# A change to a kernel

A Trainium2 kernel in raw Bass. Each change is traced through the code before it is run; then its result is given, and at the end why.

## The inputs

From the reference program:

~~~python
kernel_name = 'mk_adj_ffn_d4_adj_r2_6a4dfa'
~~~

The reference program's inputs, by name, type and shape:

~~~text
x: float32 [64, 128, 128]
adj: float32 [64, 128, 128]
L0_gnn_w_se: float32 [3, 128]
L0_gnn_b_se: float32 [3]
L0_gnn_conv1_w: float32 [128, 128, 1]
L0_gnn_bn1_g: float32 [128]
L0_gnn_bn1_b: float32 [128]
L0_gnn_bn1_m: float32 [128]
L0_gnn_bn1_v: float32 [128]
L0_gnn_conv2_w: float32 [128, 128, 17]
L0_gnn_bn2_g: float32 [128]
L0_gnn_bn2_b: float32 [128]
L0_gnn_bn2_m: float32 [128]
L0_gnn_bn2_v: float32 [128]
L0_gnn_w_msg: float32 [128, 128]
L0_gnn_b_msg: float32 [128]
L0_gnn_w_ih: float32 [384, 256]
L0_gnn_b_ih: float32 [384]
L0_gnn_w_hh: float32 [384, 128]
L0_gnn_b_hh: float32 [384]
L0_ffn_Wg: float32 [128, 8]
L0_ffn_bg: float32 [8]
L0_ffn_W1: float32 [8, 128, 256]
L0_ffn_b1: float32 [8, 256]
L0_ffn_W2: float32 [8, 256, 128]
L0_ffn_b2: float32 [8, 128]
L1_gnn_W_w: float32 [128, 128]
L1_gnn_W_b: float32 [128]
L1_gnn_A: float32 [128, 128]
L1_gnn_gate_w: float32 [1, 256]
L1_gnn_gate_b: float32 [1]
L1_ffn_router_w1: float32 [128, 64]
L1_ffn_router_b1: float32 [64]
L1_ffn_router_w2: float32 [64, 6]
L1_ffn_router_b2: float32 [6]
L1_ffn_expert_w1: float32 [6, 128, 128]
L1_ffn_expert_b1: float32 [6, 128]
L1_ffn_expert_w2: float32 [6, 128, 128]
L1_ffn_expert_b2: float32 [6, 128]
L1_ffn_expert_w3: float32 [6, 128, 128]
L1_ffn_expert_b3: float32 [6, 128]
L2_gnn_Wv: float32 [128, 128]
L2_gnn_bv: float32 [128]
L2_gnn_Wk: float32 [128, 128]
L2_gnn_bk: float32 [128]
L2_gnn_Wq: float32 [128, 128]
L2_gnn_bq: float32 [128]
L2_gnn_Wo: float32 [128, 128]
L2_gnn_bo: float32 [128]
L2_ffn_Wq_pk: float32 [128, 1024]
L2_ffn_pk_keys: float32 [2, 128, 8, 64]
L2_ffn_Wq: float32 [128, 1024]
L2_ffn_keys_table: float32 [131072, 128]
L2_ffn_values_table: float32 [131072, 128]
L2_ffn_Wo: float32 [1024, 128]
L3_gnn_eps: float32 [1]
L3_gnn_W1: float32 [128, 256]
L3_gnn_b1: float32 [256]
L3_gnn_W2: float32 [256, 128]
L3_gnn_b2: float32 [128]
L3_ffn_Wr: float32 [128, 8]
L3_ffn_br: float32 [8]
L3_ffn_ln_g: float32 [8, 128]
L3_ffn_ln_b: float32 [8, 128]
L3_ffn_W1: float32 [8, 128, 512]
L3_ffn_b1: float32 [8, 512]
L3_ffn_W2: float32 [8, 512, 128]
L3_ffn_b2: float32 [8, 128]
~~~

## The kernel

This version passes the check below. Parts that the changes do not touch are left out, as marked.

~~~python
from contextlib import ExitStack
import concourse.bass as bass
from concourse import mybir
F32 = mybir.dt.float32
U32 = mybir.dt.uint32
ALU = mybir.AluOpType
ACT = mybir.ActivationFunctionType
AXX = mybir.AxisListType.X
P = 128
B = 64
GRAPHS = 4
T = GRAPHS * P
GROUPS = B // GRAPHS
TAPS = 17
PAD = TAPS // 2
HEADS = 8
TOPK = 16
NUM_KEYS = 128
NUM_KV = NUM_KEYS ** 2
DK = 64
RING = 24
PER_TILE = HEADS * TOPK
NEG = 9.0e15
LOW = -3.0e38
PACE = 0.8
EPS = 1e-5
HALF = TOPK // 2
CAND_RECTS = [(0, 1, 0, 16), (1, 1, 0, 8), (2, 1, 0, 5), (3, 1, 0, 4), (4, 1, 0, 3), (5, 3, 0, 2), (8, 8, 0, 1)]
CODE_RECTS = [(0, 1, 0, 8), (1, 1, 0, 4), (2, 2, 0, 2), (4, 4, 0, 1),
              (0, 1, 8, 8), (1, 1, 4, 4), (2, 1, 2, 3), (3, 1, 2, 2), (4, 1, 1, 2), (5, 3, 1, 1), (8, 8, 0, 1)]
def pairs_of(rects):
    return [(i, j) for i0, ni, j0, nj in rects for i in range(i0, i0 + ni) for j in range(j0, j0 + nj)]
CAND = len(pairs_of(CAND_RECTS))
CAND_HALF = len([1 for i, j in pairs_of(CAND_RECTS) if (i + 1) * (j + 1) <= HALF])
CODE = 2 * NUM_KV
WEIGHTS = [("c1", P), ("c2", TAPS * P), ("wse", 3), ("wmsg", P), ("wih", 6 * P), ("whh", 3 * P),
# ... lines 37 to 40 left out
COLS = [("bn1", 4), ("bn2", 4), ("bih", 3), ("bhh", 3), ("bse", 1), ("f0b1", 16), ("g1b", 1), ("f1rb1", 1),
        ("f1b1", 6), ("f1b2", 6), ("g2bk", 1), ("g2bq", 1), ("g3eps", 1), ("g3b1", 2), ("lng", 8), ("lnb", 8),
        ("f3b1", 32), ("gateb", 1), ("gatew", 256), ("rank", CAND)]
ROWS = [("bmsg", P), ("bg", 8), ("g1b", P), ("rb2", 6), ("bv", P), ("bo", P), ("g3b2", P), ("br", 8)]
def offsets(parts):
    at, out = 0, {}
    for name, n in parts:
        out[name] = (at, n)
        at += n
    return out, at
class Steps:
    def __init__(self, sem, names):
        self.sem = sem
        self.value = {n: k + 1 for k, n in enumerate(names)}
        self.count = len(names)
    def at(self, name, turn=0):
        return self.value[name] + turn * self.count
def build(nc, x_d, adj_d, table_d, wbig_d, cols_d, rows_d, b2_d, out_d):
# ... lines 59 to 61 left out
    with ExitStack() as ctx:
        def sb(name, shape, dt=F32):
            return ctx.enter_context(nc.sbuf_tensor(name, shape, dt))[:]
        w_first = woff["f0wg"][0]
        weights_in = ctx.enter_context(nc.semaphore("weights_in"))
        sems = []
        def sem(name):
            sems.append(ctx.enter_context(nc.semaphore(name)))
            return sems[-1]
        wbig = sb("wbig", [P, wn])
        cols = sb("cols", [P, cn])
        b2 = sb("b2", [8, 3 * P])
        ident = sb("ident", [P, P])
        causal = sb("causal", [P, P])
        iota8 = sb("iota8", [P, 8])
        head_base = sb("head_base", [P, HEADS])
        ones = sb("ones", [P, P])
        rows = sb("rows", [1, rn])
        eps_col = sb("eps_col", [P, 1])
        bn_scale = sb("bn_scale", [P, 2])
        bn_shift = sb("bn_shift", [P, 2])
        gru_bias = sb("gru_bias", [P, 2])
        eps1 = sb("eps1", [P, 1])
        def W(name, a=0, n=None):
            o, size = woff[name]
            return wbig[:, o + a:o + (size if n is None else a + n)]
        def C(name, k=0, n=1):
            return cols[:, coff[name][0] + k:coff[name][0] + k + n]
        def R(name):
            o, n = roff[name]
            return rows[:, o:o + n]
        x_cur = sb("x_cur", [P, T])
        x_mid = sb("x_mid", [P, T])
        x_old = sb("x_old", [P, T])
        adj_row = sb("adj_row", [P, T])
        adjT = sb("adjT", [P, T])
        adjT_mid = sb("adjT_mid", [P, T])
        adjT_old = sb("adjT_old", [P, T])
        xn = sb("xn", [P, T])
# ... lines 101 to 108 left out
        std = sb("std", [P, GRAPHS])
        rstd = sb("rstd", [P, GRAPHS])
        tmps = sb("tmps", [P, 7 * T])
        tmp = [tmps[:, k * T:(k + 1) * T] for k in range(7)]
        h1pad = sb("h1pad", [P, GRAPHS, P + 2 * PAD])
        sml = [sb(f"sml{k}", [P, GRAPHS, 8]) for k in range(5)]
        idx8 = sb("idx8", [P, GRAPHS, 8], U32)
        col4 = [sb(f"col4{k}", [P, GRAPHS]) for k in range(4)]
        expert_wT = sb("expert_wT", [8, T])
        coord, coord_sq, sq_row, coord_m2 = tmp[5][0:3, :], tmp[4][0:3, :], tmp[6][0:1, :], expert_wT[0:3, :]
        simb = sb("simb", [P, 2, 8, P])
        simr = tmps[:, 2 * T:4 * T].rearrange("p (u k) -> p u k", u=8)
        score = sb("score", [P, GRAPHS, 2, HEADS, TOPK])
        place = sb("place", [P, GRAPHS, 2, HEADS, TOPK], U32)
        placef = place.bitcast(F32)
        cand, code = (tmp[k][:, 0:HEADS * CAND].rearrange("p (h c) -> p h c", h=HEADS) for k in (4, 5))
        fscore, pos, posf, fidx = (tmp[6][:, k * PER_TILE:(k + 1) * PER_TILE].rearrange("p (h k) -> p h k", h=HEADS)
                                   for k in range(4))
        pos = pos.bitcast(U32)
        wsum = sb("wsum", [P, 2 * HEADS])
        simb_flat = simb.rearrange("p a b c -> p (a b c)")
        at_look = HEADS // 2 * HALF * CAND
        look_best = simb_flat[:, 0:HEADS * HALF * CAND_HALF].rearrange("p (h k c) -> p h k c", h=HEADS, k=HALF)
        look_rest = simb_flat[:, 0:at_look].rearrange("p (h k c) -> p h k c", h=HEADS // 2, k=HALF)
        candr = simb_flat[:, at_look:at_look + HEADS * CAND].rearrange("p (h c) -> p h c", h=HEADS)
        at_q = sb("at_q", [P, T])
        at_k = sb("at_k", [P, T])
        at_s = sb("at_s", [P, T])
        at_max = sb("at_max", [P, HEADS])
        at_sum = sb("at_sum", [P, HEADS])
        xq_last = sb("xq_last", [P, P])
        ps = [ctx.enter_context(nc.psum_tensor(f"ps{k}", [P, 512], F32))[:] for k in range(8)]
        setup_in = sem("setup_in")
        setup_pool = sem("setup_pool")
        x_in = sem("x_in")
        adj_in = sem("adj_in")
        x_out = sem("x_out")
        dve_chain = sem("dve_chain")
        act_chain = sem("act_chain")
        ring_full = [sem(f"ring_full{k}") for k in range(RING)]
        sums_done = sem("sums_done")
        def steps(stage, pe, act, dve):
            return tuple(Steps(sem(f"{stage}_{e}"), n) for e, n in (("pe", pe), ("act", act), ("dve", dve)))
        LN_P, LN_A, LN_D = ["xnT"], ["std", "xnT"], ["var", "xn"]
        G0 = steps("l0gnn", ["adjT", *LN_P, "h1", "s", "sq", "conv", "dist", "msg", "nmp", "gh", "r", "z", "gi", "o"],
                   ["adjT", *LN_A, "h1", "s", "sq", "xconv", "exp", "msg", "nmp", "r", "z", "n"],
                   [*LN_D, "s2", "conv", "A", "pre_n", "o", "x"])
        def blocks_of(experts, blocks):
            return [(e, b) for e in range(experts) for b in range(blocks)]
        def moe_steps(stage, route_pe, route_act, route_dve, experts, blocks, layers):
            ks = blocks_of(experts, blocks)
            normed = stage == "l3ffn"
            pe = [("route", r) for r in route_pe] + ["wT", "b"]
            pe += pe_order(ks) if layers == 2 else pe_order_3layers(experts)
            act = [("route", r) for r in route_act] + ["wT"]
            act += [("act", *k) for k in ks] if layers == 2 else act_order_3layers(experts)
            dve = [("route", r) for r in route_dve] + ["w"] + [("xe", 0), ("xe", 1)] * normed + ["b"]
            dve += dve_order(experts, normed)
            return steps(stage, [*LN_P, *pe], [*LN_A, *act], [*LN_D, *dve])
        def pe_order(ks):
            out = []
            for n in range(len(ks) + 1):
                if n < len(ks):
                    out.append(("h", *ks[n]))
                if n >= 1:
                    out.append(("acc", *ks[n - 1]))
            return out
        def pe_order_3layers(experts):
            out = []
            for n in range(experts + 2):
                if n < experts:
                    out.append(("h1", n))
                if 1 <= n <= experts:
                    out.append(("h2", n - 1))
                if n >= 2:
                    out.append(("acc", n - 2, 0))
            return out
        def act_order_3layers(experts):
            out = []
            for n in range(experts + 1):
                if n < experts:
                    out.append(("act1", n))
                if n >= 1:
                    out.append(("act", n - 1, 0))
            return out
        def dve_order(experts, normed):
            out = []
            for e in range(experts):
                out += [x_of(e, experts)] + [("xe", e + 2)] * (normed and e + 2 < experts)
            return out
        def x_of(e, experts):
            return ("x", e) if e < experts - 1 else "x"
        F0 = moe_steps("l0ffn", ["gate"], [], [], 8, 2, 2)
        F1 = moe_steps("l1ffn", ["rh", "gate"], ["rh", "exp", "exp2"], ["max", "gap"], 6, 1, 3)
        F3 = moe_steps("l3ffn", ["gate", "xn2T"], ["exp", "std2", "xn2T"], ["max", "var2", "xn2"], 8, 4, 2)
        G1 = steps("l1gnn", [*LN_P, "hT", "h", "hA", "e", "hp"], [*LN_A, "hT", "h", "hA", "exp", "hp", "coeff"],
                   [*LN_D, "e", "att", "logit", "x"])
        G2 = steps("l2gnn", [*LN_P, "v", "q", "k", "s", "pT", "oT", "y"], [*LN_A, "v", "q", "k", "exp", "pT", "oT"],
                   [*LN_D, "s", "p", "x"])
        blk = range(8)
        PK = steps("search", [*LN_P, *[n for b in blk for n in (("q", b), ("sim", b, 0), ("sim", b, 1))]],
                   [*LN_A, *[n for b in blk for n in (("q", b), ("sim", b))]],
                   [*LN_D, *[("top", b) for b in blk], "num"])
        EARLY = steps("early", [], ["w"], [(n, g) for g in (0, 1) for n in ("gap", "idx")])
        LATE = steps("late", [], [("w", 2), ("w", 3)], [(n, g) for g in (2, 3) for n in ("gap", "idx")])
        AT = steps("attend", ["q0", "q1", "k0", "k1", "s0", "s1", "pT0", "pT1", "o0", "o1", "y"],
                   ["q0", "q1", "k0", "k1", "e0", "e1", "pT0", "pT1", "o0", "o1"],
                   ["s0", "s1", "p0", "p1", "x"])
        G3 = steps("l3gnn", [*LN_P, "agg", "h0", "h1", "y"], [*LN_A, "h0", "h1"], [*LN_D, "h", "x"])
        def v4(ap):
            return ap.rearrange("p (g d) -> p g d", g=GRAPHS)
        def tok(ap, g):
            return ap[:, g * P:(g + 1) * P]
        class Chain:
            def __init__(self, eng, s):
                self.eng, self.sem, self.n = eng, s, 0
            def link(self, ins):
                ins.then_inc(self.sem, 1)
                self.n += 1
                self.eng.wait_ge(self.sem, self.n)
        def ln_dve(dve, ch, S, x, out, fill):
            Pe, A, D = S
            for g in range(GRAPHS):
                ins = nc.vector.bn_stats(bn_st[:, g, :], tok(x, g))
            ch.link(ins)
            for g in range(GRAPHS):
                ins = nc.vector.bn_aggr(bn_mv[:, g, :], bn_st[:, g, :])
            ins.then_inc(D.sem, 1)
            fill(4)
            dve.wait_ge(A.sem, A.at("std"))
            ch.link(nc.vector.reciprocal(rstd, std))
            for g in range(GRAPHS):
                ins = nc.vector.tensor_scalar(tok(out, g), tok(x, g), bn_mv[:, g, 0:1], rstd[:, g:g + 1],
                                              ALU.subtract, ALU.mult)
            ins.then_inc(D.sem, 1)
            dve.wait_ge(D.sem, D.at("xn"))
        def ln_act(act, S, var="var"):
            Pe, A, D = S
            act.wait_ge(D.sem, D.at(var))
            nc.scalar.activation(std, bn_mv[:, :, 1], ACT.Sqrt, bias=eps_col[:, 0:1]).then_inc(A.sem, 1)
        def xnT_act(act, S, to=xnT):
            Pe, A, D = S
            act.wait_ge(Pe.sem, Pe.at("xnT"))
            nc.scalar.copy(to, ps[0]).then_inc(A.sem, 1)
        def ln_pe(pe, S):
            Pe, A, D = S
            pe.wait_ge(D.sem, D.at("xn"))
            for g in range(GRAPHS):
                ins = nc.tensor.transpose(tok(ps[0], g), tok(xn, g), ident)
            ins.then_inc(Pe.sem, 1)
        def mm(out, lhsT, rhs, start, stop):
            return nc.tensor.matmul(out, lhsT, rhs, start=start, stop=stop, skip_group_check=True)
        def bias_row(out, row, n):
            return mm(out, ones[0:1, :], row.unsqueeze(1).to_broadcast([1, GRAPHS, n]), True, False)
        def chunk(ap, k, n=P):
            return ap[:, k * n:(k + 1) * n]
        def l0gnn_pe(pe):
            Pe, A, D = G0
            pe.wait_ge(adj_in, 16)
            for g in range(GRAPHS):
                ins = nc.tensor.transpose(tok(ps[1], g), tok(adj_row, g), ident)
            ins.then_inc(Pe.sem, 1)
            ln_pe(pe, G0)
            pe.wait_ge(A.sem, A.at("xnT"))
            mm(ps[1], W("c1"), xnT, True, True).then_inc(Pe.sem, 1)
            mm(ps[3][0:3, :], W("wse"), xnT, True, True).then_inc(Pe.sem, 1)
            pe.wait_ge(D.sem, D.at("s2"))
            mm(ps[4][0:1, :], ones[0:3, 0:1], coord_sq, True, True).then_inc(Pe.sem, 1)
            pe.wait_ge(A.sem, A.at("h1"))
            for k in range(TAPS):
                ins = mm(ps[2], chunk(W("c2"), k), h1pad[:, :, k:k + P], k == 0, k == TAPS - 1)
            ins.then_inc(Pe.sem, 1)
            pe.wait_ge(A.sem, A.at("sq"))
            for g in range(GRAPHS):
                mm(tok(ps[0], g), tok(sq_row, g), ones[0:1, :], True, False)
                mm(tok(ps[0], g), ones[0:1, :], tok(sq_row, g), False, False)
                ins = mm(tok(ps[0], g), tok(coord_m2, g), tok(coord, g), False, True)
            ins.then_inc(Pe.sem, 1)
            bias_row(ps[1], R("bmsg"), P)
            for g in range(GRAPHS):
                ins = mm(tok(ps[1], g), tok(xnT, g), W("wmsg"), False, g == GRAPHS - 1)
            ins.then_inc(Pe.sem, 1)
            pe.wait_ge(D.sem, D.at("A"))
            pe.wait_ge(A.sem, A.at("msg"))
            for g in range(GRAPHS):
                ins = mm(tok(ps[3], g), tok(tmp[2], g), tok(tmp[1], g), True, True)
            ins.then_inc(Pe.sem, 1)
            mm(ps[4], chunk(W("whh"), 2), xnT, True, True).then_inc(Pe.sem, 1)
            pe.wait_ge(A.sem, A.at("nmp"))
            for k, bank in enumerate((0, 1, 2)):
                mm(ps[bank], chunk(W("wih"), k), tmp[0], True, False)
# ... lines 300 to 303 left out
            pe.wait_ge(D.sem, D.at("o"))
            for g in range(GRAPHS):
                ins = nc.tensor.transpose(tok(ps[3], g), tok(tmp[4], g), ident)
            ins.then_inc(Pe.sem, 1)
        def l0gnn_act(act, ch):
            Pe, A, D = G0
            act.wait_ge(Pe.sem, Pe.at("adjT"))
            nc.scalar.copy(adjT, ps[1]).then_inc(A.sem, 1)
            ln_act(act, G0)
            xnT_act(act, G0)
            act.wait_ge(Pe.sem, Pe.at("h1"))
            nc.scalar.activation(h1pad[:, :, PAD:PAD + P], v4(ps[1]), ACT.Relu, bias=bn_shift[:, 0:1],
                                 scale=bn_scale[:, 0:1]).then_inc(A.sem, 1)
            act.wait_ge(Pe.sem, Pe.at("s"))
            nc.scalar.activation(coord, ps[3][0:3, :], ACT.Identity, bias=C("bse")[0:3, :]).then_inc(A.sem, 1)
            act.wait_ge(Pe.sem, Pe.at("sq"))
            nc.scalar.copy(sq_row, ps[4][0:1, :]).then_inc(A.sem, 1)
            act.wait_ge(D.sem, D.at("conv"))
            nc.scalar.activation(tmp[0], tmp[0], ACT.Relu, bias=bn_shift[:, 1:2]).then_inc(A.sem, 1)
            act.wait_ge(Pe.sem, Pe.at("dist"))
            nc.scalar.activation(tmp[1], ps[0], ACT.Exp, scale=-1.0).then_inc(A.sem, 1)
            act.wait_ge(Pe.sem, Pe.at("msg"))
            nc.scalar.activation(tmp[2], ps[1], ACT.Relu).then_inc(A.sem, 1)
            act.wait_ge(Pe.sem, Pe.at("nmp"))
            nc.scalar.copy(tmp[3], ps[3]).then_inc(A.sem, 1)
            for k, name in enumerate("rz"):
                act.wait_ge(Pe.sem, Pe.at(name))
                nc.scalar.activation(tmp[4 + k], ps[k], ACT.Sigmoid, bias=gru_bias[:, k:k + 1])\
                    .then_inc(A.sem, 1)
            act.wait_ge(D.sem, D.at("pre_n"))
            nc.scalar.activation(tmp[6], tmp[6], ACT.Tanh, bias=C("bih", 2)).then_inc(A.sem, 1)
        def l0gnn_dve(dve, ch, fill):
            Pe, A, D = G0
            dve.wait_ge(x_in, 16)
            ln_dve(dve, ch, G0, x_cur, xn, fill)
            fill(6)
            dve.wait_ge(A.sem, A.at("s"))
            nc.vector.tensor_scalar(coord_m2, coord, -2.0, None, ALU.mult)
            nc.vector.tensor_tensor(coord_sq, coord, coord, ALU.mult).then_inc(D.sem, 1)
            fill(18)
            dve.wait_ge(Pe.sem, Pe.at("conv"))
            nc.vector.scalar_tensor_tensor(tmp[0], ps[2], bn_scale[:, 1:2], xnT, ALU.mult, ALU.add)\
                .then_inc(D.sem, 1)
            fill(9)
            dve.wait_ge(A.sem, A.at("exp"))
            nc.vector.tensor_tensor(tmp[1], tmp[1], adjT, ALU.mult).then_inc(D.sem, 1)
            fill(12)
            dve.wait_ge(A.sem, A.at("r"))
            dve.wait_ge(Pe.sem, Pe.at("gh"))
            ch.link(nc.vector.scalar_tensor_tensor(tmp[6], ps[4], C("bhh", 2), tmp[4], ALU.add, ALU.mult))
            dve.wait_ge(Pe.sem, Pe.at("gi"))
            nc.vector.tensor_tensor(tmp[6], ps[2], tmp[6], ALU.add).then_inc(D.sem, 1)
            fill(10)
            dve.wait_ge(A.sem, A.at("n"))
# ... lines 358 to 364 left out
        def gate_pe(w, n, row):
            mm(ps[1][:, 0:GRAPHS * n], ones[0:1, :], row.unsqueeze(1).to_broadcast([1, GRAPHS, n]), True, False)
            for g in range(GRAPHS):
                ins = mm(ps[1][:, g * n:(g + 1) * n], w(g)[0], w(g)[1], False, g == GRAPHS - 1)
            return ins
        def wT_pe(pe, S):
            Pe, A, D = S
            pe.wait_ge(D.sem, D.at("w"))
            for g in range(GRAPHS):
                ins = nc.tensor.transpose(tok(ps[2][0:8, :], g), sml[4][:, g, :], ident)
            ins.then_inc(Pe.sem, 1)
            pe.wait_ge(A.sem, A.at("wT"))
        def wT_act(act, S):
            Pe, A, D = S
            act.wait_ge(Pe.sem, Pe.at("wT"))
            nc.scalar.copy(expert_wT, ps[2][0:8, :]).then_inc(A.sem, 1)
        def bias_pe(pe, S, which, experts):
            Pe, A, D = S
            for g in range(GRAPHS):
                ins = mm(tok(ps[4], g), tok(expert_wT[0:experts, :], g), b2[0:experts, which * P:(which + 1) * P],
                         True, True)
            ins.then_inc(Pe.sem, 1)
        def acc_pe(pe, S, e, b, blocks, hidden, w2, experts):
            Pe, A, D = S
            pe.wait_ge(A.sem, A.at(("act", e, b)))
            if b == 0 and e >= 2:
                pe.wait_ge(D.sem, D.at(x_of(e - 2, experts)))
            for g in range(GRAPHS):
                ins = mm(tok(ps[2 + e % 2], g), tok(hidden, g), w2, b == 0 and g == 0, b == blocks - 1)
            ins.then_inc(Pe.sem, 1)
        def experts_pe(pe, S, experts, blocks, w1, w2, hidden, rhs):
            Pe, A, D = S
            ks = blocks_of(experts, blocks)
            for kind, e, b in pe_order(ks):
# ... lines 399 to 406 left out
                else:
                    acc_pe(pe, S, e, b, blocks, hidden[n % 3], chunk(w2, n), experts)
        def experts_act(act, S, experts, blocks, bias, hidden, some=None):
            Pe, A, D = S
            ks = blocks_of(experts, blocks)
            for n, (e, b) in enumerate(ks):
                if some is not None and e not in some:
                    continue
                act.wait_ge(Pe.sem, Pe.at(("h", e, b)))
                if n >= 3:
                    act.wait_ge(Pe.sem, Pe.at(("acc", *ks[n - 3])))
                nc.scalar.activation(hidden[n % 3], ps[n % 2], ACT.Gelu, bias=C(bias, n)).then_inc(A.sem, 1)
        def expert_dve(dve, S, e, experts, blocks, x, xe=None, xT=None):
            Pe, A, D = S
# ... lines 421 to 431 left out
        def expert_in_dve(dve, S, e, blocks, xe, xT):
            Pe, A, D = S
            if e >= 2:
                dve.wait_ge(Pe.sem, Pe.at(("h", e - 2, blocks - 1)))
            nc.vector.tensor_scalar(xe[e % 2], xT, C("lng", e), C("lnb", e), ALU.mult, ALU.add)\
                .then_inc(D.sem, 1)
        def top2_dve(dve, ch, scores):
            for g in range(GRAPHS):
                ins = nc.vector.max(sml[1][:, g, :], scores[:, g, :])
            ch.link(ins)
            for g in range(GRAPHS):
                ins = nc.vector.max_index(idx8[:, g, :], sml[1][:, g, :], scores[:, g, :])
            ch.link(ins)
            ch.link(nc.vector.tensor_copy(sml[4], idx8))
            it = iota8.unsqueeze(1).to_broadcast([P, GRAPHS, 8])
            nc.vector.tensor_tensor(sml[2], sml[4][:, :, 0:1].to_broadcast([P, GRAPHS, 8]), it, ALU.is_equal)
            ch.link(nc.vector.tensor_tensor(sml[3], sml[4][:, :, 1:2].to_broadcast([P, GRAPHS, 8]), it, ALU.is_equal))
        def b8(ap):
            return ap.unsqueeze(2).to_broadcast([P, GRAPHS, 8])
        def l0ffn_pe(pe):
            Pe, A, D = F0
            ln_pe(pe, F0)
            pe.wait_ge(A.sem, A.at("xnT"))
            gate_pe(lambda g: (tok(xnT, g), W("f0wg")), 8, R("bg")).then_inc(Pe.sem, 1)
            wT_pe(pe, F0)
            bias_pe(pe, F0, 0, 8)
            experts_pe(pe, F0, 8, 2, W("f0w1"), W("f0w2"), tmp, None)
        def l0ffn_act(act, ch, late):
            ln_act(act, F0)
            xnT_act(act, F0)
            wT_act(act, F0)
            experts_act(act, F0, 8, 2, "f0b1", tmp)
            if late:
                weights_act(act, LATE, 2)
        def l0ffn_dve(dve, ch, fill, late):
            Pe, A, D = F0
            ln_dve(dve, ch, F0, x_cur, xn, fill)
# ... lines 469 to 472 left out
            nc.vector.tensor_tensor(sml[4], sml[2], sml[3], ALU.add).then_inc(D.sem, 1)
            if late:
                def experts_step(s):
                    if s == 0:
                        fill(4)
                    for e in (2 * s, 2 * s + 1):
                        expert_dve(dve, F0, e, 8, 2, x_cur)
                lookup_dve(dve, ch, fill, 2, LATE, experts_step)
                weights_dve(dve, ch, LATE, 2, 1)
            else:
                for e in range(8):
                    expert_dve(dve, F0, e, 8, 2, x_cur)
            dve.wait_ge(D.sem, D.at("x"))
        def l1ffn_pe(pe):
# ... lines 487 to 494 left out
            for item in pe_order_3layers(6):
# ... lines 496 to 505 left out
                else:
                    acc_pe(pe, F1, e, 0, 1, tmp[e % 2], chunk(W("f1w3"), e), 6)
        def l1ffn_act(act, ch, late):
            Pe, A, D = F1
            ln_act(act, F1)
# ... lines 511 to 519 left out
            for item in act_order_3layers(6):
                e = item[1]
                if item[0] == "act1":
                    act.wait_ge(Pe.sem, Pe.at(("h1", e)))
                    if e >= 2:
                        act.wait_ge(Pe.sem, Pe.at(("h2", e - 2)))
                    nc.scalar.activation(tmp[2 + e % 2], ps[0], ACT.Relu, bias=C("f1b1", e)).then_inc(A.sem, 1)
                else:
                    act.wait_ge(Pe.sem, Pe.at(("h2", e)))
                    if e >= 2:
                        act.wait_ge(Pe.sem, Pe.at(("acc", e - 2, 0)))
                    nc.scalar.activation(tmp[e % 2], ps[1], ACT.Relu, bias=C("f1b2", e)).then_inc(A.sem, 1)
            if late:
                weights_act(act, LATE, 3)
        def softmax6_dve(dve, ch, S, n, bank):
            Pe, A, D = S
            lg = bank[:, 0:GRAPHS * n].rearrange("p (g e) -> p g e", g=GRAPHS)
            nc.vector.memset(sml[0], -1.0)
            ch.link(nc.vector.tensor_reduce(col4[0], lg, AXX, ALU.max))
            nc.vector.tensor_tensor(sml[1][:, :, 0:n], lg, col4[0].unsqueeze(2).to_broadcast([P, GRAPHS, n]),
                                    ALU.subtract).then_inc(D.sem, 1)
            dve.wait_ge(A.sem, A.at(("route", "exp")))
            ch.link(nc.vector.tensor_reduce(col4[1], sml[1][:, :, 0:n], AXX, ALU.add))
            ch.link(nc.vector.reciprocal(col4[2], col4[1]))
            ch.link(nc.vector.tensor_tensor(sml[0][:, :, 0:n], sml[1][:, :, 0:n],
                                            col4[2].unsqueeze(2).to_broadcast([P, GRAPHS, n]), ALU.mult))
        def l1ffn_dve(dve, ch, fill, late):
            Pe, A, D = F1
            ln_dve(dve, ch, F1, x_cur, xn, fill)
# ... lines 549 to 561 left out
                def experts_step(s):
                    if s == 0:
                        fill(10)
                    for e in ((0, 1), (2, 3), (4,), (5,))[s]:
                        expert_dve(dve, F1, e, 6, 1, x_cur)
# ... lines 567 to 573 left out
        def l3route_pe(pe):
            Pe, A, D = F3
            ln_pe(pe, F3)
            pe.wait_ge(A.sem, A.at("xnT"))
            gate_pe(lambda g: (tok(l3T, g), W("f3wr")), 8, R("br")).then_inc(Pe.sem, 1)
            pe.wait_ge(D.sem, D.at(("route", "xn2")))
            for g in range(GRAPHS):
                ins = nc.tensor.transpose(tok(ps[3], g), tok(tmp[5], g), ident)
            ins.then_inc(Pe.sem, 1)
            wT_pe(pe, F3)
        def l3experts_pe(pe):
            bias_pe(pe, F3, 2, 8)
            experts_pe(pe, F3, 8, 4, W("f3w1"), W("f3w2"), l3_hidden, l3_in)
        def l3route_act(act, ch):
            Pe, A, D = F3
            ln_act(act, F3)
            xnT_act(act, F3, l3T)
            act.wait_ge(D.sem, D.at(("route", "max")))
            nc.scalar.activation(sml[1], sml[1], ACT.Exp).then_inc(A.sem, 1)
            act.wait_ge(D.sem, D.at(("route", "var2")))
            nc.scalar.activation(std, bn_mv[:, :, 1], ACT.Sqrt, bias=eps_col[:, 0:1]).then_inc(A.sem, 1)
            act.wait_ge(Pe.sem, Pe.at(("route", "xn2T")))
            nc.scalar.copy(l3T, ps[3]).then_inc(A.sem, 1)
            wT_act(act, F3)
        def l3experts_act(act, some=None):
            experts_act(act, F3, 8, 4, "f3b1", l3_hidden, some)
# ... lines 600 to 631 left out
        def l3expert_dve(dve, e):
            expert_dve(dve, F3, e, 8, 4, x_old, l3_in, l3T)
        def l3experts_dve(dve, ch, fill):
            for e in range(8):
                fill(6.8)
                l3expert_dve(dve, e)
# ... lines 638 to 657 left out
        def l1gnn_act(act, ch):
# ... lines 659 to 661 left out
            act.wait_ge(Pe.sem, Pe.at("hT"))
            nc.scalar.activation(tmp[0], ps[1], ACT.Identity, bias=C("g1b")).then_inc(A.sem, 1)
            act.wait_ge(Pe.sem, Pe.at("h"))
            nc.scalar.copy(tmp[1], ps[2]).then_inc(A.sem, 1)
# ... lines 666 to 674 left out
            act.wait_ge(D.sem, D.at("logit"))
            nc.scalar.activation(col4[3], col4[2], ACT.Sigmoid, bias=C("gateb")).then_inc(A.sem, 1)
        def l1gnn_dve(dve, ch, fill):
            Pe, A, D = G1
# ... lines 679 to 687 left out
            fill(7)
            dve.wait_ge(A.sem, A.at("exp"))
            ch.link(nc.vector.reciprocal(col4[2], col4[1]))
            for g in range(GRAPHS):
# ... lines 692 to 738 left out
        def l2gnn_act(act, ch):
# ... lines 740 to 744 left out
            act.wait_ge(Pe.sem, Pe.at("q"))
            nc.scalar.activation(tmp[1], ps[2], ACT.Relu, bias=C("g2bq")).then_inc(A.sem, 1)
            act.wait_ge(Pe.sem, Pe.at("k"))
            nc.scalar.activation(tmp[2], ps[3], ACT.Relu, bias=C("g2bk")).then_inc(A.sem, 1)
            act.wait_ge(D.sem, D.at("s"))
            for g in range(GRAPHS):
# ... lines 751 to 757 left out
        def l2gnn_dve(dve, ch, fill):
# ... lines 759 to 767 left out
            fill(6)
            dve.wait_ge(A.sem, A.at("exp"))
            ch.link(nc.vector.reciprocal(col4[2], col4[1]))
            nc.vector.tensor_tensor(v4(tmp[3]), v4(tmp[3]), col4[2].unsqueeze(2).to_broadcast([P, GRAPHS, P]),
# ... lines 772 to 781 left out
            def queries(b):
                if b >= 2:
                    pe.wait_ge(A.sem, A.at(("q", b - 2)))
                mm(ps[b % 2], chunk(W("pkq"), b), xnT, True, True).then_inc(Pe.sem, 1)
# ... lines 786 to 810 left out
        def weights_act(act, S, g, graphs=1):
            Pe, A, D = S
            act.wait_ge(D.sem, D.at(("gap", g)))
            w = wgt_cur[:, (g + 1 - graphs) * PER_TILE:(g + 1) * PER_TILE]
            nc.scalar.activation(w, w, ACT.Exp).then_inc(A.sem, 1)
        def early_act(act, tail):
            if tail:
                l3experts_act(act)
            weights_act(act, EARLY, 1, 2)
# ... lines 820 to 847 left out
        def sums_of_pairs(dst, rects, a, c):
            o = 0
            for i, ni, j, nj in rects:
                ins = nc.vector.tensor_tensor(dst[:, :, o:o + ni * nj].rearrange("p h (i j) -> p h i j", i=ni),
                                              a[:, :, i:i + ni].unsqueeze(3).to_broadcast([P, HEADS, ni, nj]),
                                              c[:, :, j:j + nj].unsqueeze(2).to_broadcast([P, HEADS, ni, nj]),
                                              ALU.add)
                o += ni * nj
            return ins
        def lookup_dve(dve, ch, fill, g, S, between=lambda s: None):
# ... lines 858 to 897 left out
        def weights_dve(dve, ch, S, g, graphs):
            Pe, A, D = S
            w = wgt_cur[:, (g + 1 - graphs) * PER_TILE:(g + 1) * PER_TILE].rearrange("p (h k) -> p h k", k=TOPK)
            total = wsum[:, 0:graphs * HEADS]
            dve.wait_ge(A.sem, A.at("w" if graphs == 2 else ("w", g)))
            ch.link(nc.vector.tensor_reduce(total, w, AXX, ALU.add))
            ch.link(nc.vector.reciprocal(total, total))
            ch.link(nc.vector.tensor_tensor(w, w, total.unsqueeze(2).to_broadcast([P, graphs * HEADS, TOPK]), ALU.mult))
# ... lines 906 to 914 left out
                def experts_step(s):
                    if tail:
                        fill(1)
                        l3expert_dve(dve, 4 * g + s)
                lookup_dve(dve, ch, fill, g, EARLY, experts_step)
            weights_dve(dve, ch, EARLY, 1, 2)
        def late_act(act, ch):
            for g in (2, 3):
                weights_act(act, LATE, g)
        def late_dve(dve, ch, fill):
            for g in (2, 3):
                lookup_dve(dve, ch, fill, g, LATE)
                weights_dve(dve, ch, LATE, g, 1)
        def gather_pool(pool):
            for n in range(GRAPHS * PER_TILE):
                t, k, h = n // PER_TILE, n % PER_TILE // HEADS, n % HEADS
                if n % PER_TILE == 0 and t >= 2:
                    pool.wait_ge(LATE[2].sem, LATE[2].at(("idx", t)))
                if n >= RING:
                    pool.wait_ge(sums_done, n - RING + 1)
# ... lines 935 to 998 left out
        def attend_act(act, turn):
# ... lines 1000 to 1006 left out
            for f in range(2):
                w = at_buf[f][2]
                act.wait_ge(D.sem, D.at(f"s{f}", turn))
                for j in range(4):
                    h = 4 * f + j
                    ins = nc.scalar.activation(chunk(w, j), chunk(w, j), ACT.Exp, bias=at_max[:, h:h + 1],
                                               accum_out=at_sum[:, h:h + 1])
                ins.then_inc(A.sem, 1)
# ... lines 1015 to 1041 left out
        def l3gnn_pe(pe):
# ... lines 1043 to 1050 left out
            bias_row(ps[4], R("g3b2"), P)
            pe.wait_ge(A.sem, A.at("h1"))
            for g in range(GRAPHS):
                for b in range(2):
# ... lines 1055 to 1057 left out
        def l3gnn_act(act, ch):
            Pe, A, D = G3
            ln_act(act, G3)
            xnT_act(act, G3)
            for b in range(2):
                act.wait_ge(Pe.sem, Pe.at(f"h{b}"))
                nc.scalar.activation(tmp[1 + b], ps[2 + b], ACT.Relu, bias=C("g3b1", b)).then_inc(A.sem, 1)
        def l3gnn_dve(dve, ch, fill):
            Pe, A, D = G3
            ln_dve(dve, ch, G3, x_old, xn, fill)
            fill(3)
            dve.wait_ge(A.sem, A.at("xnT"))
            dve.wait_ge(Pe.sem, Pe.at("agg"))
            nc.vector.scalar_tensor_tensor(tmp[0], xnT, eps1[:, 0:1], ps[1], ALU.mult, ALU.add)\
                .then_inc(D.sem, 1)
            fill(14)
            dve.wait_ge(Pe.sem, Pe.at("y"))
            nc.vector.tensor_tensor(x_old, x_old, ps[4], ALU.add).then_inc(D.sem, 1)
            dve.wait_ge(D.sem, D.at("x"))
        with nc.Block() as block:
            @block.sync
            def _(sp):
                sp.dma_start(cols, cols_d).then_inc(setup_in, 16)
                sp.dma_start(rows, rows_d).then_inc(setup_in, 16)
                sp.dma_start(b2, b2_d).then_inc(setup_in, 16)
                sp.dma_start(wbig[:, 0:w_first], wbig_d[:, 0:w_first]).then_inc(setup_in, 16)
                sp.wait_ge(setup_in, 64)
# ... lines 1085 to 1091 left out
                pool.affine_select(out=causal, in_=causal, compare_op=ALU.is_ge, fill=LOW, base=0,
                                   pattern=[[-1, P]], channel_multiplier=1)
                pool.iota(iota8, [[1, 8]], base=0, channel_multiplier=0, allow_small_or_imprecise_dtypes=True)
                pool.iota(head_base, [[1, HEADS]], base=0, channel_multiplier=0,
                          allow_small_or_imprecise_dtypes=True)
                pool.memset(ones, 1.0)
                pool.memset(eps_col, EPS)
                pool.memset(h1pad, 0.0).then_inc(setup_pool, 1)
            @block.vector
            def _(dve):
                ch = Chain(dve, dve_chain)
                dve.wait_ge(setup_in, 64)
                dve.wait_ge(setup_pool, 2)
                ch.link(nc.vector.tensor_scalar(head_base, head_base, float(NUM_KV), None, ALU.mult))
                ch.link(nc.vector.tensor_scalar(eps1, C("g3eps"), 1.0, None, ALU.add))
                nc.vector.tensor_tensor(gru_bias, C("bih", 0, 2), C("bhh", 0, 2), ALU.add)
                dve.wait_ge(act_chain, 1)
                ch.link(nc.vector.reciprocal(bn_scale, bn_scale))
                for k, name in enumerate(("bn1", "bn2")):
                    s, d = bn_scale[:, k:k + 1], bn_shift[:, k:k + 1]
                    ch.link(nc.vector.tensor_tensor(s, s, C(name, 0), ALU.mult))
                    ch.link(nc.vector.tensor_tensor(d, s, C(name, 2), ALU.mult))
                    ch.link(nc.vector.tensor_tensor(d, C(name, 1), d, ALU.subtract))
            @block.scalar
            def _(act):
                act.wait_ge(setup_in, 64)
                act.wait_ge(setup_pool, 2)
                nc.scalar.activation(bn_scale[:, 0:1], C("bn1", 3), ACT.Sqrt, bias=eps_col[:, 0:1])
                nc.scalar.activation(bn_scale[:, 1:2], C("bn2", 3), ACT.Sqrt, bias=eps_col[:, 0:1])\
                    .then_inc(act_chain, 1)
        nums = [s.num for s in sems]
        assert max(nums) - min(nums) + 1 == len(nums)
        all_sems = range(min(nums), max(nums) + 1)
        nc.all_engine_barrier(sems_to_clear=all_sems)
        x_g = x_d.rearrange("(i g) n d -> i n g d", g=GRAPHS)
        adj_g = adj_d.rearrange("(i g) n m -> i n g m", g=GRAPHS)
        out_g = out_d.rearrange("(i g) n d -> i n g d", g=GRAPHS)
        STAGES = dict(search=[(PK[2], ("top", 7))], early=[(EARLY[2], ("idx", 1))], l3gnn=[(G3[2], "x")],
                      l3experts=[(F3[2], "x")], l0gnn=[(G0[2], "x")], l0ffn=[(F0[2], "x")], l1gnn=[(G1[2], "x")],
                      l1ffn=[(F1[2], "x")], l2gnn=[(G2[2], "x")])
        def one_pass(i, front, gather, tail):
            parts = [(tail, "last"), (front, "l0gnn"), (front, "l0ffn"), (gather and not front, "late"),
                     (front, "l1gnn"), (gather, 0), (front, "l1ffn"), (front, "l2gnn"),
                     (tail, "l3gnn"), (gather, 1), (front, "search"), (gather, 2), (tail, "l3route"), (front, "early"),
                     (tail and not front, "l3experts"), (True, "keep")]
            order = [name for on, name in parts if on]
            turns = [st for st in order if st in ("last", 0, 1, 2)]
            def attention(n):
                st, before = order[n], STAGES.get(order[n - 1], []) if n else []
                if order[n - 1] == "early" and tail:
                    before = before + STAGES["l3experts"]
                if st == "last":
                    return turns.index(st), None, xq_last, tok(x_old, GRAPHS - 1), before
                return turns.index(st), st, tok(xnT_mid, st), tok(x_mid, st), before
            total = GRAPHS * PER_TILE if gather else 0
            with nc.Block() as block:
                @block.sync
                def _(sp):
                    if front:
                        sp.dma_start(v4(x_cur), x_g[i]).then_inc(x_in, 16)
                        sp.dma_start(v4(adj_row), adj_g[i]).then_inc(adj_in, 16)
                        if not gather:
                            sp.dma_start(wbig[:, w_first:], wbig_d[:, w_first:]).then_inc(weights_in, 16)
                    if tail:
                        sp.wait_ge(F3[2].sem, F3[2].at("x"))
                        sp.dma_start(out_g[i - 2], v4(x_old)).then_inc(x_out, 16)
                        sp.wait_ge(x_out, 16)
                @block.gpsimd
                def _(pool):
                    if gather:
                        gather_pool(pool)
                @block.tensor
                def _(pe):
                    for n, st in enumerate(order):
                        if st == "l0ffn" and not gather:
                            pe.wait_ge(weights_in, 16)
                        if st in turns:
                            turn, t, xq, _, before = attention(n)
                            attend_pe(pe, turn, t, xq, before)
                        elif st not in ("keep", "late") and (st != "early" or tail):
                            {"l3gnn": l3gnn_pe, "l3route": l3route_pe, "l3experts": l3experts_pe,
                             "early": l3experts_pe, "l0gnn": l0gnn_pe, "l0ffn": l0ffn_pe,
                             "l1gnn": l1gnn_pe, "l1ffn": l1ffn_pe, "l2gnn": l2gnn_pe, "search": search_pe}[st](pe)
                @block.scalar
                def _(act):
                    ch = Chain(act, act_chain)
                    for st in order:
# ... lines 1179 to 1187 left out
                        else:
                            {"l3gnn": l3gnn_act, "l3route": l3route_act,
                             "l3experts": lambda act, ch: l3experts_act(act),
                             "early": lambda act, ch: early_act(act, tail), "late": late_act, "l0gnn": l0gnn_act,
                             "l0ffn": lambda act, ch: l0ffn_act(act, ch, gather), "l1gnn": l1gnn_act,
                             "l1ffn": lambda act, ch: l1ffn_act(act, ch, gather), "l2gnn": l2gnn_act,
                             "search": search_act}[st](act, ch)
                    if gather:
                        ch.link(nc.scalar.copy(adjT_old, adjT_mid))
                    if front:
                        nc.scalar.copy(adjT_mid, adjT)
                @block.vector
                def _(dve):
# ... lines 1201 to 1204 left out
                    def sums(upto):
                        while done[0] < min(total, free[0] * PER_TILE, upto):
                            sum_dve(dve, done[0], tail)
                            done[0] += 1
                        due[0] = max(due[0], done[0])
                    def fill(n):
                        due[0] += n * PACE
                        sums(int(due[0]))
                    for n, st in enumerate(order):
# ... lines 1214 to 1219 left out
                        elif st != "keep":
                            {"l3gnn": l3gnn_dve, "l3route": l3route_dve, "l3experts": l3experts_dve,
                             "early": lambda dve, ch, fill: early_dve(dve, ch, fill, gather, tail), "late": late_dve,
                             "l0gnn": l0gnn_dve, "l0ffn": lambda dve, ch, fill: l0ffn_dve(dve, ch, fill, gather),
                             "l1gnn": l1gnn_dve, "l1ffn": lambda dve, ch, fill: l1ffn_dve(dve, ch, fill, gather),
                             "l2gnn": l2gnn_dve,
                             "search": search_dve}[st](dve, ch, fill)
                    sums(total)
# ... lines 1228 to 1240 left out
def kernel(**inputs):
# ... lines 1242 to 1245 left out
    def rows_first(w):
        e, k, n = w.shape
        return w.reshape(e, k // P, P, n).transpose(2, 0, 1, 3).reshape(P, -1)
    def pad(v, n=P):
        return np.concatenate([v, np.zeros((n - v.shape[0],) + v.shape[1:], v.dtype)])
# ... lines 1251 to 1266 left out
    colp = dict(
        bn1=np.stack([a[f"L0_gnn_bn1_{k}"] for k in "gbmv"], 1),
        bn2=np.stack([a[f"L0_gnn_bn2_{k}"] for k in "gbmv"], 1),
        bih=a["L0_gnn_b_ih"].reshape(3, P).T, bhh=a["L0_gnn_b_hh"].reshape(3, P).T,
        bse=pad(a["L0_gnn_b_se"])[:, None], f0b1=a["L0_ffn_b1"].reshape(16, P).T, g1b=a["L1_gnn_W_b"][:, None],
        f1rb1=pad(a["L1_ffn_router_b1"])[:, None], f1b1=a["L1_ffn_expert_b1"].T, f1b2=a["L1_ffn_expert_b2"].T,
        g2bk=a["L2_gnn_bk"][:, None], g2bq=a["L2_gnn_bq"][:, None],
# ... lines 1274 to 1285 left out
    for name, arr in (("x", a["x"]), ("adj", a["adj"]), ("table", table), ("wbig", wbig), ("cols", cols),
# ... lines 1287 to 1289 left out
        args.append(nc.dram_tensor(f"in_{name}_dram", arr.shape, mybir.dt.from_np(arr.dtype),
                                   kind="ExternalInput").ap())
    args.append(nc.dram_tensor("out_0_dram", a["x"].shape, F32, kind="ExternalOutput").ap())
# ... lines 1293 to 1296 left out
~~~

## The check

Each version is built for the chip and then run in the instruction-level simulator with its race detector on. The run must end, and the outputs must be finite and agree with the reference within bounds. A version can fail by a data race, a semaphore race, a deadlock, NaN or inf, wrong values, a read of memory that it has not written, or a refusal by the build. The simulator fills memory that was never written with NaN and refuses most reads of bytes that still belong to an earlier tile. The race detector takes semaphore waits and drains, with what follows from them, as order. Queue order serves between TensorE's matmuls and transposes, except in the row-tile case below; on another engine it does not order a compute instruction's write after an earlier compute instruction's read, whatever the distance. It also counts as data races, when nothing orders them, two engines on one PSUM bank and 32-partition quadrant, reads included; two matmuls from different row tiles of one tiling mode into one bank and quadrant; and two Pool instructions in which different Q7 cores both read or both write the same 16 partitions, the cores being counted from each operand's start partition. A wait on an engine's compute instruction covers its earlier compute instructions. Most reads of SBUF or PSUM bytes last written under another tensor's name are refused, padding included.

## Change 1, to the kernel above

~~~diff
--- before.py
+++ after.py
@@ -82,6 +82,7 @@
         bn_shift = sb("bn_shift", [P, 2])
         gru_bias = sb("gru_bias", [P, 2])
         eps1 = sb("eps1", [P, 1])
+        bse_m2 = sb("bse_m2", [P, 1])
         def W(name, a=0, n=None):
             o, size = woff[name]
             return wbig[:, o + a:o + (size if n is None else a + n)]
@@ -121,7 +122,7 @@
         score = sb("score", [P, GRAPHS, 2, HEADS, TOPK])
         place = sb("place", [P, GRAPHS, 2, HEADS, TOPK], U32)
         placef = place.bitcast(F32)
-        cand, code = (tmp[k][:, 0:HEADS * CAND].rearrange("p (h c) -> p h c", h=HEADS) for k in (4, 5))
+        cand = tmp[4][:, 0:HEADS * CAND].rearrange("p (h c) -> p h c", h=HEADS)
         fscore, pos, posf, fidx = (tmp[6][:, k * PER_TILE:(k + 1) * PER_TILE].rearrange("p (h k) -> p h k", h=HEADS)
                                    for k in range(4))
         pos = pos.bitcast(U32)
@@ -138,6 +139,7 @@
         at_sum = sb("at_sum", [P, HEADS])
         xq_last = sb("xq_last", [P, P])
         ps = [ctx.enter_context(nc.psum_tensor(f"ps{k}", [P, 512], F32))[:] for k in range(8)]
+        code = ps[5][:, 0:HEADS * CAND].rearrange("p (h c) -> p h c", h=HEADS)
         setup_in = sem("setup_in")
         setup_pool = sem("setup_pool")
         x_in = sem("x_in")
@@ -151,8 +153,8 @@
             return tuple(Steps(sem(f"{stage}_{e}"), n) for e, n in (("pe", pe), ("act", act), ("dve", dve)))
         LN_P, LN_A, LN_D = ["xnT"], ["std", "xnT"], ["var", "xn"]
         G0 = steps("l0gnn", ["adjT", *LN_P, "h1", "s", "sq", "conv", "dist", "msg", "nmp", "gh", "r", "z", "gi", "o"],
-                   ["adjT", *LN_A, "h1", "s", "sq", "xconv", "exp", "msg", "nmp", "r", "z", "n"],
-                   [*LN_D, "s2", "conv", "A", "pre_n", "o", "x"])
+                   ["adjT", *LN_A, "h1", "s", "s2", "sq", "xconv", "exp", "msg", "nmp", "r", "z", "n"],
+                   [*LN_D, "conv", "A", "pre_n", "o", "x"])
         def blocks_of(experts, blocks):
             return [(e, b) for e in range(experts) for b in range(blocks)]
         def moe_steps(stage, route_pe, route_act, route_dve, experts, blocks, layers):
@@ -272,7 +274,7 @@
             pe.wait_ge(A.sem, A.at("xnT"))
             mm(ps[1], W("c1"), xnT, True, True).then_inc(Pe.sem, 1)
             mm(ps[3][0:3, :], W("wse"), xnT, True, True).then_inc(Pe.sem, 1)
-            pe.wait_ge(D.sem, D.at("s2"))
+            pe.wait_ge(A.sem, A.at("s2"))
             mm(ps[4][0:1, :], ones[0:3, 0:1], coord_sq, True, True).then_inc(Pe.sem, 1)
             pe.wait_ge(A.sem, A.at("h1"))
             for k in range(TAPS):
@@ -316,6 +318,8 @@
                                  scale=bn_scale[:, 0:1]).then_inc(A.sem, 1)
             act.wait_ge(Pe.sem, Pe.at("s"))
             nc.scalar.activation(coord, ps[3][0:3, :], ACT.Identity, bias=C("bse")[0:3, :]).then_inc(A.sem, 1)
+            nc.scalar.activation(coord_m2, ps[3][0:3, :], ACT.Identity, bias=bse_m2[0:3, :], scale=-2.0)
+            nc.scalar.activation(coord_sq, ps[3][0:3, :], ACT.Square, bias=C("bse")[0:3, :]).then_inc(A.sem, 1)
             act.wait_ge(Pe.sem, Pe.at("sq"))
             nc.scalar.copy(sq_row, ps[4][0:1, :]).then_inc(A.sem, 1)
             act.wait_ge(D.sem, D.at("conv"))
@@ -337,9 +341,6 @@
             dve.wait_ge(x_in, 16)
             ln_dve(dve, ch, G0, x_cur, xn, fill)
             fill(6)
-            dve.wait_ge(A.sem, A.at("s"))
-            nc.vector.tensor_scalar(coord_m2, coord, -2.0, None, ALU.mult)
-            nc.vector.tensor_tensor(coord_sq, coord, coord, ALU.mult).then_inc(D.sem, 1)
             fill(18)
             dve.wait_ge(Pe.sem, Pe.at("conv"))
             nc.vector.scalar_tensor_tensor(tmp[0], ps[2], bn_scale[:, 1:2], xnT, ALU.mult, ALU.add)\
@@ -1104,6 +1105,7 @@
                 dve.wait_ge(setup_pool, 2)
                 ch.link(nc.vector.tensor_scalar(head_base, head_base, float(NUM_KV), None, ALU.mult))
                 ch.link(nc.vector.tensor_scalar(eps1, C("g3eps"), 1.0, None, ALU.add))
+                nc.vector.tensor_scalar(bse_m2, C("bse"), -2.0, None, ALU.mult)
                 nc.vector.tensor_tensor(gru_bias, C("bih", 0, 2), C("bhh", 0, 2), ALU.add)
                 dve.wait_ge(act_chain, 1)
                 ch.link(nc.vector.reciprocal(bn_scale, bn_scale))
@@ -1128,7 +1130,8 @@
         out_g = out_d.rearrange("(i g) n d -> i n g d", g=GRAPHS)
         STAGES = dict(search=[(PK[2], ("top", 7))], early=[(EARLY[2], ("idx", 1))], l3gnn=[(G3[2], "x")],
                       l3experts=[(F3[2], "x")], l0gnn=[(G0[2], "x")], l0ffn=[(F0[2], "x")], l1gnn=[(G1[2], "x")],
-                      l1ffn=[(F1[2], "x")], l2gnn=[(G2[2], "x")])
+                      l1ffn=[(F1[2], "x")], l2gnn=[(G2[2], "x")],
+                      late=[(LATE[2], ("idx", 3))])
         def one_pass(i, front, gather, tail):
             parts = [(tail, "last"), (front, "l0gnn"), (front, "l0ffn"), (gather and not front, "late"),
                      (front, "l1gnn"), (gather, 0), (front, "l1ffn"), (front, "l2gnn"),
~~~

### Trace

1. The hunks, in order.
 - `bse_m2`: new [P,1] SBUF tensor.
 - `code`: moves from `tmp[5]` to `ps[5]`; `cand` stays in `tmp[4]`.
 - G0 lists: "s2" leaves the DVE list and enters the ACT list after "s".
 - `l0gnn_pe`: the wait before the "sq" matmul goes from D to A.
 - `l0gnn_act`: two activations write `coord_m2` (`expert_wT[0:3]`) and `coord_sq` (`tmp[4][0:3]`) from `ps[3][0:3]`.
 - `l0gnn_dve`: a wait on A "s" and two instructions go.
 - Setup: one DVE write of `bse_m2`.
 - STAGES gains `late=[(LATE[2], ("idx", 3))]`.

2. Operand `bse_m2`. `nc.vector.tensor_scalar(bse_m2, C("bse"), -2.0, None, ALU.mult)` follows `dve.wait_ge(setup_in, 64)`, so `cols` has landed. Partitions past 3 come from `pad`, hence zeros. The instruction has no increment of its own. Later in the same queue, `ch.link(nc.vector.reciprocal(bn_scale, bn_scale))` and the bn links increment and are waited for, which covers earlier DVE instructions. `nc.all_engine_barrier` then precedes the first pass, where ACT reads it. Its neighbours write `eps1` and `gru_bias`, which are different tensors. Growth is 4 bytes per partition before padding, so no space sum is needed.

3. Values of the ACT work. The Trainium skill's ScalarE page gives func(scale * in + bias). The first activation makes c = s + b. The second makes -2s + (-2b) = -2c. The third makes (s + b)^2 = c^2. All three match the old results up to rounding. The inputs are fp32 PSUM reads on partitions 0 to 2 and the outputs are SBUF, both legal on ScalarE. Each bias is a slice of three partitions.

4. Counts in G0. ACT list values: adjT 1, std 2, xnT 3, h1 4, s 5, s2 6, sq 7, xconv 8, exp 9, msg 10, nmp 11, r 12, z 13, n 14. The printed increments run in that order: `coord` gives 5, `coord_sq` 6, `sq_row` 7, the `tmp[0]` Relu 8, and so on. `coord_m2` has none and needs none. DVE list: var 1, xn 2, conv 3, A 4, pre_n 5, o 6, x 7. The printed increments agree through pre_n; those of "o" and "x" lie in lines 358 to 364, left out and untouched by the diff. No reference to D "s2" remains in the printed lines.

5. Is there a cycle? PE "s" needs only A "xnT". ACT then makes s and s2 with no further wait. PE waits for A >= 6 and issues "sq". ACT waits for Pe "sq" and writes `sq_row`. PE meanwhile passes A "h1" and runs conv, then waits for A "sq". DVE waits for Pe "conv". Every arrow goes forward.

6. Ordering of `coord_m2` and `coord_sq`. The "sq" matmul reads `coord_sq` behind A 6. The "dist" matmuls read `coord_m2`, `coord` and `sq_row` behind A 7; that wait covers the unsignalled `coord_m2` write. Next overwrite of `tmp[4]`: ACT's sigmoid r, behind Pe "r", which follows PE "sq". Next overwrite of `expert_wT`: `wT_act` in l0ffn, behind Pe "wT", after "dist". Earlier users of `expert_wT` are the experts of the previous pass, in an earlier block. DVE work of "last" in the same pass precedes D "var", which ACT has waited for in `ln_act`.

7. Bank `ps[3]`. ACT now reads it three times. The next PE write there is "nmp", behind A "msg" (10), which covers all three. During the reads PE writes banks 4 and 2. No conflict.

8. Did the removed DVE wait on A "s" guard anything else? The next DVE instruction reads `xnT`, written by ACT at 3, and `ps[2]`. It waits for Pe "conv", and PE had waited for A "xnT" and "h1" before conv, so order follows. `adjT` and `tmp[1]` are read behind A "exp"; `tmp[4]` behind A "r". Nothing loses its guard. Two `fill` calls becoming adjacent only shifts when sums issue.

9. `code` in PSUM: size and legality. CAND = 16+8+5+4+3+6+8 = 50; 8 heads give 400 fp32 columns, 1600 bytes, inside one 2 KiB bank. `ps` is now defined before `code`, so the name exists. `sums_of_pairs` writes through `nc.vector.tensor_tensor` in fp32, which VectorE may write to PSUM. The PSUM page warns that a VectorE instruction may take only one tensor input from PSUM; the candidates for partners (`look_best`, `cand`, `rank`, `place`, `posf`) are all SBUF. The body of `lookup_dve` is left out, so its exact operands cannot be checked.

10. Who else uses `ps[5]` while a lookup runs? In l0ffn and in early, concurrent experts use `ps[n % 2]`, `ps[2 + e % 2]` and `ps[4]`; `wT` uses bank 2 and the gate bank 1. In l1ffn the printed experts use banks 0, 1, 2 and 3, and its bias goes to bank 4 if made by `bias_pe`; part of `l1ffn_pe` is left out. None of those printed touches 5.

11. Do attention stages overlap a lookup? With front, gather and tail the order is last, l0gnn, l0ffn, l1gnn, 0, l1ffn, l2gnn, l3gnn, 1, search, 2, l3route, early, keep. Attention 0 is gated by l1gnn "x", after lookup 2. Lookup 3 comes in DVE order after attention 0's DVE steps, whose "x" is at the end of the AT lists, after PE "y". Attention 1 is gated by l3gnn "x", after lookup 3. The early lookups follow attention 2 on DVE, and the next attention is in another block. l1gnn and l2gnn on PE begin with the norm, behind DVE's "xn", which is after each lookup.

12. The drain pass with gather and without front: last, late, 0, l3gnn, 1, 2, and so on. Here attention 0 follows late directly, and formerly `STAGES.get("late", [])` gave no wait, so PE could have entered `ps[5]` during lookup 3. The new entry adds D >= LATE "idx",3 = 4. `late_dve` issues gap 2, idx 2, gap 3, idx 3 before the DVE reaches attention 0. Its ACT counterpart `weights_act` precedes attention on ACT, needing only "gap". So the wait is met without a cycle. That idx 3 follows the last read of `code` fits its role as the index result, though the line is left out.

13. Reuse of `code` between lookups. Writes and reads are both on DVE, as when it lay in `tmp[5]`; the ordering among them rests on chain links in `lookup_dve`, left out. The diff alters no instruction there.

14. Weighing. No fault is found in the printed lines. The riskiest new access is DVE's `code` in `ps[5]` beside attention on PE; in the drain pass it is closed by `late=[(LATE[2], ("idx", 3))]`, elsewhere by the stage gates. The residue is unseen use of `ps[5]` or a second PSUM operand in `lookup_dve`. The forecast is a pass.

Verdict before the run: it passes the check (chance of passing: 83 in 100).

### Result

The version passed the check. It also gave the right result on a Trainium2 chip.

## Why change 1 passed

A near version failed with a data race:

~~~text
PsumBankConflict: PSUM bank conflict (core 0): PE WRITE(ps5) and the earlier DVE WRITE(ps5) both use PSUM bank 5, partitions 0-31, and nothing orders them: the earlier instruction is DVE instruction #22611 and engine PE is only synchronized with DVE instructions through #22600.
Prior Instruction I-16487 : DVE TensorTensor out=[dt.float32@ps5_set+16:[[512, 128], [50, 8], [1, 4]]] in=[dt.float32@place_set+516:[[1024, 128], [16, 8], [1, 4]], dt.float32@place_set+640:[[1024, 128], [16, 8], [0, 4], [1, 1]]] op=AluOpType.add 
[cut]
~~~

From that version to this one:

~~~diff
--- before.py
+++ after.py
@@ -1131,5 +1131,6 @@
         STAGES = dict(search=[(PK[2], ("top", 7))], early=[(EARLY[2], ("idx", 1))], l3gnn=[(G3[2], "x")],
                       l3experts=[(F3[2], "x")], l0gnn=[(G0[2], "x")], l0ffn=[(F0[2], "x")], l1gnn=[(G1[2], "x")],
-                      l1ffn=[(F1[2], "x")], l2gnn=[(G2[2], "x")])
+                      l1ffn=[(F1[2], "x")], l2gnn=[(G2[2], "x")],
+                      late=[(LATE[2], ("idx", 3))])
         def one_pass(i, front, gather, tail):
             parts = [(tail, "last"), (front, "l0gnn"), (front, "l0ffn"), (gather and not front, "late"),
~~~

The fragile place is `code = ps[5][:, 0:HEADS * CAND]`. VectorE now writes and reads candidate codes in a PSUM bank, so each lookup must be ordered against any TensorE write of `ps[5]`. The deciding rule is stated in the check and on the Trainium skill's PSUM page: two engines on one bank and 32-partition quadrant must be ordered.

In a pass with `gather` and without `front`, `order` puts "late" directly before attention 0. `before` comes from `STAGES.get(order[n - 1], [])`. Without a "late" key it is empty, so PE gets no stage wait. `late=[(LATE[2], ("idx", 3))]` gives PE a wait for value 4 of the late DVE semaphore, the last lookup's index result.

The near version lacks only that entry. Its message shows a PE write to `ps5` against DVE #22611, with PE synchronized with DVE only through #22600. The DVE instruction is an add whose inputs are graph 2's `place_set` slices, 4 by 1 per head, and whose output starts at column 16 of 50 per head: the rectangle (4, 4, 0, 1) of `CODE_RECTS`. So it is a `sums_of_pairs` write of `code`. That the PE write is attention 0's first use of `ps5` is likely, as `attend_pe` is left out.

With `code` in `tmp[5]`, in SBUF, no PSUM bank was shared, so the missing entry did no harm.

The trace in hindsight. The forecast was right. Step 12 decided it: it found the pass where attention 0 follows "late" and the new entry that gates PE, which is the near version's exact fault.

One sentence in step 7 is false: "During the reads PE writes banks 4 and 2." PE stands at `pe.wait_ge(A.sem, A.at("s2"))`, which is met only after the last of the three reads, so the matmuls into `ps[4]` and `ps[2]` follow the reads. The conclusion of that step, no conflict, still holds.

Steps 9, 10 and 13 rested on left-out lines of `lookup_dve` and `l1ffn_pe`, and step 11 on unseen attention code. The pass settles these doubts for the simulator, and the correct chip result supports the values there.

To carry over. When a VectorE scratch buffer moves from SBUF into a PSUM bank that TensorE also writes, check for every stage order, drain passes included, that TensorE waits for the scratch's last use before its next write there.
